# A change to a kernel

A Trainium2 kernel in raw Bass. Each change is traced through the code before it is run; then its result is given, and at the end why.

## The inputs

From the reference program:

~~~python
kernel_name = 'mk_decoder_postln_d1_seqx_r8_ee6d6b'
~~~

The reference program's inputs, by name, type and shape:

~~~text
x: float32 [2, 512, 128]
ctx_1024: float32 [2, 154, 128]
L0_attn_Wq: float32 [128, 128]
L0_attn_Wk: float32 [128, 128]
L0_attn_Wv: float32 [128, 128]
L0_attn_Wf: float32 [128, 16]
L0_attn_Wbet: float32 [128, 16]
L0_attn_Wo: float32 [128, 128]
L0_attn_delta: float32 [16]
L0_attn_lamb_params: float32 [128]
L0_attn_norm_weight: float32 [128]
L0_attn_gate_w1: float32 [128, 8]
L0_attn_gate_w2: float32 [8, 128]
L0_xattn_Wq: float32 [128, 128]
L0_xattn_bq: float32 [128]
L0_xattn_Wk: float32 [128, 128]
L0_xattn_bk: float32 [128]
L0_xattn_Wv: float32 [128, 128]
L0_xattn_bv: float32 [128]
L0_xattn_Wo: float32 [128, 128]
L0_xattn_bo: float32 [128]
L0_ffn_keys: float32 [16, 128]
L0_ffn_w1: float32 [16, 512, 128]
L0_ffn_b1: float32 [16, 512]
L0_ffn_w2: float32 [16, 128, 512]
L0_ffn_b2: float32 [16, 128]
L0_ffn_rw: float32 [16, 128]
L0_ffn_rb: float32 [16]
~~~

## The kernel

This version passes the check below. Parts that the changes do not touch are left out, as marked.

~~~python
from contextlib import ExitStack
import concourse.bass as bass
from concourse import mybir
F32 = mybir.dt.float32
F32R = mybir.dt.float32r
U32 = mybir.dt.uint32
ALU = mybir.AluOpType
ACT = mybir.ActivationFunctionType
AX = mybir.AxisListType
P = 128
B, S, D = 2, 512, 128
H, DH = 16, 8
TB = S // P
G = TB * H
C = 154
CR = C - P
NQ = H // 4
E, F = 16, 512
FC = F // P
TOPK = 4
LAMBDA_LOWER = 0.25
L2_EPS = 1e-6
NORM_EPS = 1e-5
SM_SCALE = DH ** -0.5
LNEXP = "natural_log_exp_and_others"
GELU_SET = "gelu_and_others"
def bc(ap, axis, n):
    v = ap.unsqueeze(axis)
    shape = list(v.shape)
    shape[axis] = n
    return v.broadcast_to(tuple(shape))
def decoder_layer(nc, xTok, xT, ctxT, wqkv, wsmall, gw2, wo, cols, rowsb, xw, keysrw, b2, w1T, w2T, b1T, consts, out):
    ctx = ExitStack()
    with ctx:
        def sb(name, shape, dt=F32):
            return ctx.enter_context(nc.sbuf_tensor(name, shape, dt))
        def sem(name):
            return ctx.enter_context(nc.semaphore(name))
        def f(ap):
            return ap.bitcast(F32)
        PS = ctx.enter_context(nc.psum_tensor("PS", [P, 8, 512], F32))
        epst = sb("epst", [P, 2])
        x_sb = sb("x_sb", [P, B, TB, D])
        xT_sb = sb("xT_sb", [P, B, S])
        ctxT_sb = sb("ctxT_sb", [P, B, C])
        wqkv_sb = sb("wqkv_sb", [P, 3, D])
# ... lines 47 to 57 left out
        rb_row = rows_sb[:, 3 * D:3 * D + E]
        ident = const_sb[:, 0:P]
        headones = const_sb[:, P:2 * P]
        sel = const_sb[:, 2 * P:2 * P + DH * P].rearrange("p (j n) -> p j n", j=DH)
# ... lines 62 to 76 left out
        KS = sb("KS", [P, B, NQ, 4, C], F32R)
# ... lines 78 to 91 left out
        M = sb("M", [P, DH, DH + 1, G])
        U = Akk[:].rearrange("p k (j g) -> p k j g", g=G)
# ... lines 94 to 108 left out
        QS = sb("QS", [P, NQ, S], F32R)
# ... lines 110 to 130 left out
        w1H = sb("w1H", [P, 2, F], F32R)
        w1L = sb("w1L", [P, 2, F], F32R)
        w1_sb = wrep[:, 0, :, :].rearrange("p j n -> p (j n)").rearrange("p (k n) -> p k n", k=2)
        w2_sb = wrep[:, 1, :, :].rearrange("p j n -> p (j n)").rearrange("p (k c n) -> p k c n", k=2, c=FC)
        b1_sb = sb("b1_sb", [P, 2, FC])
        fin = x_sb
        scratch = Pt[:].rearrange("p r s -> p (r s)")
        kx = scratch[:, 0:NQ * B * C].rearrange("p (q n) -> p q n", q=NQ)
        vx = scratch[:, NQ * B * C:NQ * B * C + 2 * B * D].rearrange("p (k b n) -> p k b n", k=2, b=B)
        kE = scratch[:, 4 * S - E:]
        scratch = Osb[:].rearrange("p q s -> p (q s)")
        kxS = scratch[:, 0:NQ * B * C].bitcast(F32R).rearrange("p (q n) -> p q n", q=NQ)
        ctxR = scratch[:, NQ * B * C:NQ * B * C + B * 4 * 32].rearrange("p (b a n) -> p b a n", b=B, a=4)
        softtmp = scratch[:, 4 * S - D:]
        names = """ld_first ld_attn ld_late kk_free pool_set wrepv_ready w3_ready ctxR_ready lamb_abs lamb_ln lamb_ready wrep_ready
        k_ready q_ready zb_ready zf_ready gh_ready g2_ready ksum_ready ksq_ready kcp_ready ghc_ready beta_ready
        f_ready gate_ready qsq_ready qcp_ready kinv_ready qinv_ready kvec_ready qss_ready qn_ready
        rep_ready rep_used eliminated zeros_ready kk_ready tr_ready m_ready solved qsT_ready okv_ready oT_ready og_ready
        ogsq_ready ogms_ready ogr_ready attn_ready attny_ready stats_ready rstd_ready x1_ready x1T_ready x1T_sb
        xq_ready qh_ready ql_ready ms_ready mx_ready nmx_ready nm_ready mh_ready qm_ready sc_ready p_ready pv_done
        ox_sb xt_ready on_ready onT_ready onT_sb xy_ready x2_ready x2T_ready x2H_ready x2L_ready lg_ready xsq_ready
        w4_diff w4_ready g_ready gT_ready gT_sb acc_in_ready acc_init keysq_ready key_ready kE_sb kx_ready kx_sb
        vx_ready vx_sb rc_ready ks_ready v_ready cE_ready kxS_ready pool_rows factor_row ws_ready gslot_ready
        dve_chain act_chain pool_chain h_ready gelu_ready y_ready acc_done out_done fin_ready"""
        s = {n: sem(n) for n in names.split()}
        ld_w1 = [sem(f"ld_w1_{i}") for i in range(2)]
        ld_w2 = [sem(f"ld_w2_{i}") for i in range(2)]
        ld_b1 = [sem(f"ld_b1_{i}") for i in range(2)]
        wh_ready = [sem(f"wh_ready_{i}") for i in range(2)]
        block = ctx.enter_context(nc.Block())
        N_FIRST, N_ATTN, N_LATE = 5, 12, 6
        FIRST = ["k", "q", "ksum", "zb", "zf", ("rep", 0), ("rep", 1), "gh", ("rep", 2), ("rep", 3), ("rep", 4), "g2",
                 ("rep", 5), ("rep", 6), ("rep", 7), ("rep", 8), ("rep", 9)]
        FRONT = (FIRST + [("tr", 0), ("tr", 1)]
                 + [item for m in range(2, 8) for item in (("rep", m + 8), ("tr", m))],
                 FIRST + [("tr", m) for m in range(4)] + [("rep", DH + 2), ("rep", DH + 3)]
                 + [("tr", m) for m in range(4, 8)] + [("rep", n) for n in range(DH + 4, 2 * DH)])
        def front_bank(b, item):
            return FRONT[b].index(item) % 4
        def front_read(item, b):
            if isinstance(item, tuple):
                kind, n = item
                return ("rep_used", 16 * b + n + 1) if kind == "rep" else ("m_ready", 8 * b + n + 1)
            return {"q": "qcp_ready", "k": "kcp_ready", "zb": "beta_ready", "zf": "f_ready", "ksum": "kinv_ready",
                    "gh": "ghc_ready", "g2": "gate_ready"}[item], b + 1
        def h_bank(b, n):
            return n % 2 if b == 0 else (0, 1, 6, 7)[n % 4]
        def y_bank(u):
            return 2 + u % 2
        TAIL = dict(solutions=21, head_outputs=22, head_squares=25, attn_projection=27, x1_rows=29,
                    x1_transposes=31, cross_queries=32, score_maxima=34, maxima=42, scores=44, head_rows=47,
                    norm_transposes=48, cross_projection=49, x2_rows=51, x2_transposes=53, logits=54,
                    weigh=55, gate_transposes=58, bias_rows=59)
        GATES_0 = 3
        POOL_ROW, POOL_COLUMNS = 5, 4
        def update_rows(engine, scratch, k, i0, i1, step, halves=(0, 1), signal="pool_rows"):
            ni, nj = i1 - i0, DH + 1 - i0
            upd = scratch[:, 0:ni * nj * G].rearrange("p (i j g) -> p i j g", i=ni, j=nj)
            if 0 in halves:
                step(engine.tensor_tensor(upd, bc(M[:, k, i0:i1, :], 2, nj), bc(U[:, k, i0 - 1:, :], 1, ni), ALU.mult))
            if 1 in halves:
                step(engine.tensor_tensor(M[:, i0:i1, i0:, :], M[:, i0:i1, i0:, :], upd, ALU.subtract), signal)
        @block.sync
        def _(sp):
            for n, (dst, src) in enumerate((
                    (wqkv_sb[:], wqkv), (xT_sb[:, 0], xT[:, 0]), (wsmall_sb[:], wsmall), (cols_sb[:], cols),
                    (const_sb[:, 0:2 * P], consts[:, 0:2 * P]), (gw2_sb[:], gw2), (rows_sb[:, 0:D], rowsb[0]),
                    (ctxT_sb[:], ctxT), (xT_sb[:, 1], xT[:, 1]), (const_sb[:, 2 * P:], consts[:, 2 * P:]),
                    (x_sb[:], xTok), (wo_sb[:], wo))):
                sp.dma_start(dst, src).then_inc(s["ld_first" if n < N_FIRST else "ld_attn"], 16)
            for dst, src in ((rows_sb[:, D:2 * D], rowsb[1]), (rows_sb[:, 2 * D:3 * D], rowsb[2]),
                             (rows_sb[:, 3 * D:], rowsb[3]), (xw_sb, xw), (keysrw_sb, keysrw), (b2_sb, b2)):
                sp.dma_start(dst[:], src).then_inc(s["ld_late"], 16)
            def of(t, e, names):
                return t[e] if isinstance(e, int) else t[bass.ds(e, 1)].rearrange(f"o p {names} -> (o p) {names}")
            def first_weights(k, e, done):
                sp.wait_ge(s["ws_ready"], done)
                sp.dma_start(w1_sb[:, k, :], of(w1T, e, "n")).then_inc(ld_w1[k], 16)
            def second_weights(k, e, done, gelus):
                sp.wait_ge(s["gelu_ready"], gelus)
                sp.dma_start(b1_sb[:, k, :], of(b1T, e, "n")).then_inc(ld_b1[k], 16)
                sp.wait_ge(s["y_ready"], done)
                sp.dma_start(w2_sb[:, k, :, :], of(w2T, e, "c n")).then_inc(ld_w2[k], 16)
            def loop_weights(b, i, k):
                second_weights(k, sp.snap(i * 2 + k), sp.snap(i * 2 + (E * b + k - 1)),
                               sp.snap(i * (2 * FC) + FC * (E * b + k - 1)))
                first_weights(k, sp.snap(i * 2 + (k + 2)), sp.snap(i * 2 + (E * b + k + 1)))
            sp.wait_ge(s["rep_used"], 24)
            for k in range(2):
                sp.dma_start(w1_sb[:, k, :], w1T[k]).then_inc(ld_w1[k], 16)
                sp.dma_start(b1_sb[:, k, :], b1T[k]).then_inc(ld_b1[k], 16)
            for k in range(2):
                first_weights(k, 2 + k, 1 + k)
            sp.wait_ge(s["rep_used"], 32)
            for k in range(2):
                sp.dma_start(w2_sb[:, k, :, :], w2T[k]).then_inc(ld_w2[k], 16)
            with sp.Fori(1, E // 2 - 1) as i:
                for k in range(2):
                    loop_weights(0, i, k)
            for k in range(2):
                second_weights(k, E - 2 + k, E - 3 + k, FC * (E - 3 + k))
                first_weights(k, k, E - 1 + k)
            with sp.Fori(0, E // 2 - 1) as i:
                for k in range(2):
                    loop_weights(1, i, k)
            for k in range(2):
                second_weights(k, E - 2 + k, 2 * E - 3 + k, FC * (2 * E - 3 + k))
            for b in range(B):
                sp.wait_ge(s["fin_ready"], TB * (b + 1))
                sp.dma_start(out[:, b], fin[:, b]).then_inc(s["out_done"], 16)
            sp.wait_ge(s["out_done"], 16 * B)
        @block.tensor
        def _(pe):
            mm = nc.tensor.matmul
            def inc(ins, name):
                ins.then_inc(s[name], 1)
            def front(b, item):
                n = FRONT[b].index(item)
                bank = n % 4
                before = FRONT[b][bank:n:4]
                if before:
                    name, value = front_read(before[-1], b)
                    pe.wait_ge(s[name], value)
                elif b:
                    name, value = front_read(FRONT[b - 1][bank::4][-1], b - 1)
                    pe.wait_ge(s[name], value)
                xt = xT_sb[:, b, :]
                o = PS[:, bank, :]
                if item == "q":
                    for t in range(TB):
                        last = mm(o[:, t * P:(t + 1) * P], xt[:, t * P:(t + 1) * P], wq, start=True, stop=True)
                    inc(last, "q_ready")
                elif item == "k":
                    inc(mm(o, wqkv_sb[:, 1, :], xt, start=True, stop=True), "k_ready")
                elif item == "zb":
                    inc(mm(o, wfb[:, 1, :], xt, start=True, stop=True), "zb_ready")
                elif item == "zf":
                    inc(mm(o, wfb[:, 0, :], xt, start=True, stop=True), "zf_ready")
                elif item == "ksum":
                    pe.wait_ge(s["ksq_ready"], b + 1)
                    inc(mm(o, headones, sq, start=True, stop=True), "ksum_ready")
                elif item == "gh":
                    inc(mm(o[0:DH, :], gw1, xt, start=True, stop=True), "gh_ready")
                elif item == "g2":
                    pe.wait_ge(s["ghc_ready"], b + 1)
                    inc(mm(o, gw2_sb[:], gateh, start=True, stop=True), "g2_ready")
                elif item[0] == "rep":
                    kv, j = divmod(item[1], DH)
                    if (b, item) == (0, ("rep", DH)):
                        pe.wait_ge(s["wrepv_ready"], 1)
                    inc(mm(o, wrep[:, kv, j, :], xt, start=True, stop=True), "rep_ready")
                else:
                    half, t = divmod(item[1], TB)
                    pe.wait_ge(s["kk_ready"], DH * b + 4 * (half + 1))
                    for jj in range(4):
                        last = nc.tensor.transpose(o[:, jj * P:(jj + 1) * P],
                                                   Akk[:, 4 * half + jj, t * P:(t + 1) * P], ident)
                    inc(last, "tr_ready")
            def solutions(b):
                pe.wait_ge(s["solved"], b + 1)
                for t in range(TB):
                    last = nc.tensor.transpose(PS[:, 4, t * P:(t + 1) * P], xsol[:, t * P:(t + 1) * P], ident)
                inc(last, "qsT_ready")
            def head_outputs(b, js):
                for j in js:
                    pe.wait_ge(s["okv_ready"], DH * b + j + 1)
                    last = mm(PS[:, 5, :], sel[:, j, :], Akv[:, j, :], start=(j == 0), stop=(j == DH - 1))
                if j == DH - 1:
                    inc(last, "oT_ready")
            def head_squares(b):
                pe.wait_ge(s["ogsq_ready"], b + 1)
                inc(mm(PS[:, 6, :], headones, osq[:], start=True, stop=True), "ogms_ready")
            def attn_projection(b):
                pe.wait_ge(s["attn_ready"], b + 1)
                for t in range(TB):
                    last = mm(PS[:, 7, t * P:(t + 1) * P], attn[:, t * P:(t + 1) * P], wo_sb[:],
                              start=True, stop=True)
                inc(last, "attny_ready")
            def x1_transposes(b):
                pe.wait_ge(s["x1_ready"], TB * (b + 1))
                for t in range(TB):
                    last = nc.tensor.transpose(PS[:, 4, t * P:(t + 1) * P], x1[:, t, :], ident)
                inc(last, "x1T_ready")
            def cross_queries(b):
                pe.wait_ge(s["x1T_sb"], b + 1)
                for qd in (1, 2, 3, 0):
                    inc(mm(PS[0:96, 4 + qd, :], w3[:, 0, qd, :, :].rearrange("p r n -> p (r n)"), x1T[:],
                           start=True, stop=True), "xq_ready")
            def score_maxima(b, ns):
                for n in ns:
                    t, qd = divmod(n, NQ)
                    if n < 2:
                        pe.wait_ge(s["ql_ready"], NQ * (b + 1))
                    else:
                        pe.wait_ge(s["mx_ready"], NQ * TB * b + n - 1)
                    for k in range(2):
                        last = mm(PS[:, 4 + 2 * (n % 2) + k, 0:2 * C], QS[0:96, qd, t * P:(t + 1) * P],
                                  KS[0:96, b, qd, 2 * k:2 * k + 2, :].rearrange("p h c -> p (h c)"),
                                  start=True, stop=True)
                    inc(last, "ms_ready")
            def maxima_transposes(b):
                pe.wait_ge(s["nmx_ready"], b + 1)
                for t in range(TB):
                    last = nc.tensor.transpose(PS[:, 4, t * P:(t + 1) * P], nmx[:, t, :], ident)
                inc(last, "nm_ready")
            def scores(b, i):
                qd, st = divmod(i, 5)
                if i < 2:
                    pe.wait_ge(s["qm_ready"], b + 1)
                else:
                    pe.wait_ge(s["p_ready"], 20 * b + i - 1)
                keys = Kr[:, b, qd, :, :].rearrange("p a n -> p (a n)") if st == 0 else KS[:, b, qd, st - 1, 0:P]
                inc(mm(PS[:, 6 + i % 2, :], keys, QS[:, qd, :], start=True, stop=True), "sc_ready")
            def values(b, i):
                qd, st = divmod(i, 5)
# ... lines 346 to 348 left out
                if st == 0:
                    last = mm(PS[:, 4 + qd % 2, :], Vr[:, b, qd, :, :].rearrange("p a n -> p (a n)"),
                              Pt[:, i % 4, :], start=True, stop=False, skip_group_check=True)
                else:
                    a = st - 1
                    last = mm(PS[32 * a:32 * a + 32, 4 + qd % 2, :], Vm[:, b, 4 * qd + a, :], Pt[:, i % 4, :],
                              start=False, stop=True, tile_position=(0, 32 * a), skip_group_check=True)
                inc(last, "pv_done")
            def cross_step(b, i):
                values(b, i)
                if i < 18:
                    scores(b, i + 2)
            def head_rows(b):
                for t in range(TB):
                    pe.wait_ge(s["ox_sb"], NQ * (b + 1))
                    for qd in range(NQ):
                        last = nc.tensor.transpose(PS[:, 4 + t, qd * P:(qd + 1) * P],
                                                   Osb[:, qd, t * P:(t + 1) * P], ident)
                    inc(last, "xt_ready")
            def norm_transposes(b):
                pe.wait_ge(s["on_ready"], b + 1)
                for t in range(TB):
                    last = nc.tensor.transpose(
                        PS[:, 4, t * P:(t + 1) * P],
                        On[:, t * H:(t + 1) * H, :].rearrange("p h k -> p (h k)"), ident)
                inc(last, "onT_ready")
            def cross_projection(b):
                pe.wait_ge(s["onT_sb"], b + 1)
                for t in range(TB):
                    last = mm(PS[:, 5, t * P:(t + 1) * P], OnT[:, t * P:(t + 1) * P], xwo, start=True, stop=True)
                inc(last, "xy_ready")
            def x2_transposes(b):
                pe.wait_ge(s["x2_ready"], TB * (b + 1))
                for t in range(TB):
                    last = nc.tensor.transpose(PS[:, 6, t * P:(t + 1) * P], x2[:, b, t, :], ident)
                inc(last, "x2T_ready")
            def logits(b):
                pe.wait_ge(s["rc_ready"], 1)
                pe.wait_ge(s["x2L_ready"], b + 1)
                for t in range(TB):
                    o, blk = PS[:, 7, t * E:(t + 1) * E], slice(t * P, (t + 1) * P)
                    mm(o, x2H[:, b, blk], rcH[:], start=True, stop=False)
                    mm(o, x2H[:, b, blk], rcL[:], start=False, stop=False)
                    last = mm(o, x2L[:, b, blk], rcH[:], start=False, stop=True)
                inc(last, "lg_ready")
            def gate_transposes(b):
                pe.wait_ge(s["g_ready"], b + 1)
                for t in range(TB):
                    last = nc.tensor.transpose(PS[0:E, 4, t * P:(t + 1) * P], gates[:, b * TB + t, :], ident)
                inc(last, "gT_ready")
            def bias_rows(b):
                pe.wait_ge(s["gT_sb"], b + 1)
                for t in range(TB):
                    last = mm(PS[:, 5, t * P:(t + 1) * P], gatesT[:, t * P:(t + 1) * P], b2_sb[:], start=True, stop=True)
                inc(last, "acc_in_ready")
            def setup():
                pe.wait_ge(s["ld_late"], 16 * N_LATE)
                pe.wait_ge(s["w3_ready"], 1)
                pe.wait_ge(s["keysq_ready"], 1)
                inc(mm(PS[:, 4, 0:E], onesq[:], keysq[:], start=True, stop=True), "key_ready")
                pe.wait_ge(s["ctxR_ready"], 1)
                for b in range(B):
                    mm(PS[:, 5, b * D:(b + 1) * D], ctxT_sb[:, b, 0:P], xwv, start=True, stop=True)
                    last = mm(PS[:, 5, (B + b) * D:(B + b + 1) * D], ctxR[:, b, :, :].rearrange("p a n -> p (a n)"),
                              xwv, start=True, stop=True)
                inc(last, "vx_ready")
                for qd in range(NQ):
                    if qd >= 2:
                        pe.wait_ge(s["kx_sb"], qd - 1)
                    inc(mm(PS[0:96, 6 + qd % 2, 0:B * C], w3[:, 1, qd, :, :].rearrange("p r n -> p (r n)"),
                           ctxT_sb[:].rearrange("p b c -> p (b c)"), start=True, stop=True), "kx_ready")
                pe.wait_ge(s["kE_sb"], 1)
                pe.wait_ge(s["kx_sb"], NQ)
            def up_chunk(b, u, c, r=0):
                k, n = u % 2, FC * u + c
                if c == 0:
                    pe.wait_ge(s["ws_ready"], r + (E * b + u + 1))
                if b == 0 and n >= 2 or b == 1 and n < 2:
                    pe.wait_ge(s["gelu_ready"], FC * E * b + n - 1)
                elif b == 1 and n >= 4:
                    pe.wait_ge(s["gelu_ready"], r * FC + (FC * E * b + n - 3))
                o, blk = PS[:, h_bank(b, n), :], slice(c * P, (c + 1) * P)
                mm(o, w1H[:, k, blk], x2H[:, b, :], start=True, stop=False)
                mm(o, w1H[:, k, blk], x2L[:, b, :], start=False, stop=False)
                inc(mm(o, w1L[:, k, blk], x2H[:, b, :], start=False, stop=True), "h_ready")
            def down_block(b, u, t, r=0):
                if t == 0:
                    pe.wait_ge(ld_w2[u % 2], r * 8 + 16 * ((E * b + u) // 2 + 1))
                    pe.wait_ge(s["gelu_ready"], r * FC + FC * (E * b + u + 1))
                    if E * b + u >= 2:
                        pe.wait_ge(s["acc_done"], r * TB + TB * (E * b + u - 1))
                for c in range(FC):
                    last = mm(PS[:, y_bank(u), t * P:(t + 1) * P], hid[:, u % 2, c, t * P:(t + 1) * P],
                              w2_sb[:, u % 2, c, :], start=(c == 0), stop=(c == FC - 1))
                if t == TB - 1:
                    inc(last, "y_ready")
            pe.wait_ge(s["zeros_ready"], 1)
            for _ in range(3):
                mm(PS[:, 7, :], zeros[:, 0:P], zeros, start=True, stop=True)
            pe.wait_ge(s["ld_first"], 16 * N_FIRST)
            pe.wait_ge(s["wrep_ready"], 1)
            for item in FRONT[0][:5]:
                front(0, item)
            pe.wait_ge(s["wrep_ready"], 2)
            for item in FRONT[0][5:11]:
                front(0, item)
            pe.wait_ge(s["ld_attn"], 16 * (N_ATTN - N_FIRST))
            for item in FRONT[0][11:]:
                front(0, item)
            setup()
            for item in ("k", "q", "ksum", "zb", "zf", "gh", "g2"):
                front(1, item)
            pe.wait_ge(s["eliminated"], 1)
            for n in range(3):
                front(1, ("rep", n))
            solutions(0)
            head_outputs(0, range(DH))
            front(1, ("rep", 3))
            head_squares(0)
            front(1, ("rep", 4))
            front(1, ("rep", 5))
            attn_projection(0)
            front(1, ("rep", 6))
            x1_transposes(0)
            cross_queries(0)
            front(1, ("rep", 7))
            front(1, ("rep", 8))
            front(1, ("tr", 0))
            pe.wait_ge(s["ks_ready"], 1)
            score_maxima(0, range(NQ * TB))
            maxima_transposes(0)
            front(1, ("rep", 9))
            front(1, ("rep", 10))
            pe.wait_ge(s["v_ready"], 1)
            early = {0: ("tr", 1), 1: ("tr", 2), 3: ("tr", 3), 5: ("rep", 11), 7: ("tr", 4),
                     8: ("tr", 5), 10: ("tr", 6), 11: ("tr", 7), 15: ("rep", 12), 17: ("rep", 13)}
            scores(0, 0)
            scores(0, 1)
            for i in range(20):
                cross_step(0, i)
                if i in early:
                    front(1, early[i])
            head_rows(0)
            norm_transposes(0)
            cross_projection(0)
            front(1, ("rep", 14))
            front(1, ("rep", 15))
            x2_transposes(0)
            logits(0)
            pe.wait_ge(s["rep_used"], 31)
            pe.wait_ge(s["m_ready"], 16)
            for c in range(FC):
                up_chunk(0, 0, c)
            pe.wait_ge(s["rep_used"], 32)
            tail = {TAIL["solutions"]: [solutions], TAIL["head_outputs"]: [lambda b: head_outputs(b, range(0, 4))],
                    TAIL["head_outputs"] + 1: [lambda b: head_outputs(b, range(4, DH))],
                    TAIL["head_squares"]: [head_squares], TAIL["attn_projection"]: [attn_projection],
                    TAIL["x1_transposes"]: [x1_transposes], TAIL["cross_queries"]: [cross_queries],
                    TAIL["maxima"]: [maxima_transposes], TAIL["head_rows"]: [head_rows],
                    TAIL["norm_transposes"]: [norm_transposes], TAIL["cross_projection"]: [cross_projection],
                    TAIL["x2_transposes"]: [x2_transposes], TAIL["logits"]: [logits],
                    TAIL["gate_transposes"]: [gate_transposes], TAIL["bias_rows"]: [bias_rows]}
            for q in range(E * FC):
                if q == GATES_0:
                    gate_transposes(0)
                if q == GATES_0 + 1:
                    bias_rows(0)
                u, c = divmod(q + FC, FC)
                if q == TAIL["scores"]:
                    scores(1, 0)
                    scores(1, 1)
                    down_block(0, u - 1, 0)
                    for i in range(20):
                        cross_step(1, i)
                        if i in (1, 11):
                            down_block(0, u - 1, 1 + i // 10)
                        if i in (4, 9):
                            up_chunk(0, u, i // 5)
                if not 0 <= q - TAIL["scores"] < 2:
                    up_chunk(*divmod(u, E), c)
                if q == TAIL["scores"]:
                    down_block(0, u - 1, 3)
                if not 0 <= q - TAIL["scores"] < FC:
                    down_block(0, u - 1, c)
                for part in tail.get(q, ()):
                    part(1)
                if 0 <= q - TAIL["score_maxima"] < 8:
                    score_maxima(1, range(2 * (q - TAIL["score_maxima"]), 2 * (q - TAIL["score_maxima"]) + 2))
            with pe.Fori(0, E - 2, 2) as r:
                for u in (0, 1):
                    for c in range(FC):
                        up_chunk(1, u + 1, c, r)
                        down_block(1, u, c, r)
            for c in range(FC):
                up_chunk(1, E - 1, c)
                down_block(1, E - 2, c)
            for t in range(TB):
                down_block(1, E - 1, t)
        @block.scalar
        def _(act):
            A = nc.scalar.activation
            count = {}
            def step(ins, name="act_chain"):
                ins.then_inc(s[name], 1)
                count[name] = count.get(name, 0) + 1
                act.wait_ge(s[name], count[name])
            def copy(dst, src, name):
                step(nc.scalar.copy(dst, src), name)
            def norm_tables(norm):
                nc.scalar.preload_act_table_set(LNEXP)
                norm(1)
            def rsqrt(dst, src, name, scale=1.0, eps=L2_EPS):
                step(A(dst, src, ACT.Ln, bias=epst[:, 0:1] if eps == L2_EPS else epst[:, 1:2], scale=scale))
                step(A(dst, dst, ACT.Exp, scale=-0.5), name)
            def query_norms(b):
                act.wait_ge(s["qss_ready"], b + 1)
                rsqrt(qinv[:], qss[:], "qinv_ready")
            def front(b):
                bank = {x: PS[:, front_bank(b, x), :] for x in FRONT[b]}
                act.wait_ge(s["k_ready"], b + 1)
                step(A(sq, bank["k"], ACT.Square), "ksq_ready")
                if b:
                    act.wait_ge(s["kk_free"], b)
                copy(kbeta, bank["k"], "kcp_ready")
                act.wait_ge(s["q_ready"], b + 1)
                step(A(qsq, bank["q"], ACT.Square), "qsq_ready")
                act.wait_ge(s["ksum_ready"], b + 1)
                rsqrt(kinv, bank["ksum"], "kinv_ready")
                copy(qtok, bank["q"], "qcp_ready")
                if b == 0:
                    query_norms(b)
                act.wait_ge(s["zb_ready"], b + 1)
                step(A(beta, bank["zb"], ACT.Sigmoid), "beta_ready")
                act.wait_ge(s["zf_ready"], b + 1)
                step(A(fgt[:], bank["zf"], ACT.Sigmoid, bias=delta_col), "f_ready")
                act.wait_ge(s["gh_ready"], b + 1)
                copy(gateh, bank["gh"][0:DH, :], "ghc_ready")
                act.wait_ge(s["g2_ready"], b + 1)
                step(A(gateT[:, b, :], bank["g2"], ACT.Sigmoid), "gate_ready")
                nc.scalar.preload_act_table_set(LNEXP)
            def states(b, ms):
                for m in ms:
                    half, t = divmod(m, TB)
                    act.wait_ge(s["tr_ready"], 2 * TB * b + m + 1)
                    copy(M[:, :, 4 * half:4 * half + 4, t * H:(t + 1) * H].rearrange("p i j h -> p j h i"),
                         PS[:, front_bank(b, ("tr", m)), :].rearrange("p (j h i) -> p j h i", j=4, h=H), "m_ready")
            def head_squares(b):
                act.wait_ge(s["og_ready"], b + 1)
                step(A(osq[:], og[:], ACT.Square), "ogsq_ready")
            def head_norms(b):
                act.wait_ge(s["ogms_ready"], b + 1)
                rsqrt(orr[:], PS[:, 6, :], "ogr_ready", scale=1.0 / DH, eps=NORM_EPS)
            def layer_rstd(n):
                act.wait_ge(s["stats_ready"], n)
                rsqrt(rstd[:], mv[:, :, 1], "rstd_ready", eps=NORM_EPS)
            def x1_columns(b):
                act.wait_ge(s["x1T_ready"], b + 1)
                copy(x1T[:], PS[:, 4, :], "x1T_sb")
            def cross_queries(b):
                for n, qd in enumerate((1, 2, 3, 0)):
                    act.wait_ge(s["xq_ready"], NQ * b + n + 1)
                    step(A(QS[0:96, qd, :], PS[0:96, 4 + qd, :], ACT.Identity, bias=cols_sb[0:96, 3 + qd:4 + qd]),
                         "qh_ready")
            def maxima(b):
                act.wait_ge(s["nm_ready"], b + 1)
                act.wait_ge(s["v_ready"], B)
                copy(mh[96:P, :], PS[96:P, 4, :], "mh_ready")
            def exps(b, i):
                act.wait_ge(s["sc_ready"], 20 * b + i + 1)
                if i >= 4:
                    act.wait_ge(s["pv_done"], 20 * b + i - 3)
                step(A(Pt[:, i % 4, :], PS[:, 6 + i % 2, :], ACT.Exp, scale=SM_SCALE), "p_ready")
            def norm_columns(b):
                act.wait_ge(s["onT_ready"], b + 1)
                copy(OnT[:], PS[:, 4, :], "onT_sb")
            def token_squares(b):
                act.wait_ge(s["x2_ready"], TB * (b + 1))
                for t in range(TB):
                    step(A(osq[:, t * P:(t + 1) * P], x2[:, b, t, :], ACT.Square, accum_out=xsq[:, t:t + 1]),
                         "xsq_ready")
            def x2_columns(b):
                act.wait_ge(s["x2T_ready"], b + 1)
                copy(x2H[:, b, :], PS[:, 6, :], "x2H_ready")
            def top_weights(b):
                act.wait_ge(s["w4_diff"], b + 1)
                step(A(w4[:], w4[:], ACT.Exp), "w4_ready")
            def gate_columns(b):
                act.wait_ge(s["gT_ready"], b + 1)
                copy(gatesT, PS[0:E, 4, :], "gT_sb")
# ... lines 638 to 648 left out
            act.wait_ge(s["ld_first"], 16 * N_FIRST)
            front(0)
            act.wait_ge(s["ld_attn"], 16 * (N_ATTN - N_FIRST))
            step(A(softtmp, lamb_row, ACT.Abs))
            step(A(softtmp, softtmp, ACT.Exp, scale=-1.0))
            step(A(softtmp, softtmp, ACT.Ln, bias=1.0), "lamb_ln")
            act.wait_ge(s["ld_late"], 16 * N_LATE)
            step(A(keysq[:], keysrw_sb[:, 0, :], ACT.Square), "keysq_ready")
            states(0, range(8))
            act.wait_ge(s["key_ready"], 1)
            copy(kE, PS[:, 4, 0:E], "kE_sb")
            act.wait_ge(s["vx_ready"], 1)
            copy(vx.rearrange("p k b n -> p (k b n)"), PS[:, 5, :], "vx_sb")
            for qd in range(NQ):
                act.wait_ge(s["kx_ready"], qd + 1)
                step(A(kx[0:96, qd, :], PS[0:96, 6 + qd % 2, 0:B * C], ACT.Identity,
                       bias=cols_sb[0:96, 3 + NQ + qd:4 + NQ + qd]), "kx_sb")
            front(1)
            act.wait_ge(s["kxS_ready"], 1)
            for b in range(B):
                for qd in range(NQ):
                    for a in range(4):
                        A(KS[:, b, qd, a, :], f(kxS[:, qd, b * C:(b + 1) * C]), ACT.Copy,
                          scale=hmask[:, qd, a:a + 1]).then_inc(s["act_chain"], 1)
                        count["act_chain"] += 1
                act.wait_ge(s["act_chain"], count["act_chain"])
                copy(Kr[:, b, :, :, 0:CR].rearrange("p q a n -> p (q a) n"),
                     f(KS[:, b, :, :, P:C]).rearrange("p q a n -> p (q a) n"), "ks_ready")
            query_norms(1)
            head_squares(0)
            head_norms(0)
            layer_rstd(1)
            x1_columns(0)
            cross_queries(0)
            states(1, range(1))
            maxima(0)
            for i in range(20):
                exps(0, i)
            norm_columns(0)
            layer_rstd(2)
            x2_columns(0)
            token_squares(0)
            top_weights(0)
            for c in range(FC):
                gelu_chunk(0, 0, c)
            tail = {TAIL["head_squares"] - 2: [head_squares], TAIL["head_squares"]: [lambda b: norm_tables(head_norms)],
                    TAIL["x1_rows"]: [lambda b: norm_tables(lambda b: layer_rstd(3))], TAIL["x1_transposes"]: [x1_columns],
                    TAIL["cross_queries"]: [cross_queries], TAIL["maxima"]: [maxima],
                    TAIL["norm_transposes"]: [norm_columns],
                    TAIL["x2_rows"]: [lambda b: norm_tables(lambda b: layer_rstd(4))], TAIL["x2_transposes"]: [x2_columns, token_squares],
                    TAIL["weigh"]: [top_weights], TAIL["gate_transposes"]: [gate_columns]}
            for q in range(E * FC):
                u, c = divmod(q + FC, FC)
                if q == GATES_0:
                    gate_columns(0)
                if q == TAIL["scores"]:
                    for i in range(20):
                        exps(1, i)
                gelu_chunk(*divmod(u, E), c)
                for part in tail.get(q, ()):
                    part(1)
            norm_tables(lambda b: layer_rstd(5))
            nc.scalar.preload_act_table_set(GELU_SET)
            with act.Fori(0, E - 2, 2) as r:
                for u in (1, 2):
                    for c in range(FC):
                        gelu_chunk(1, u, c, r)
# ... lines 716 to 722 left out
            def step(ins, name="pool_chain"):
                ins.then_inc(s[name], 1)
                count[name] = count.get(name, 0) + 1
                pool.wait_ge(s[name], count[name])
# ... lines 727 to 777 left out
                def chunks(w):
                    return w[:, k, :].rearrange("p (c n) -> p c n", c=FC)
# ... lines 780 to 791 left out
        def _(dve):
            V = nc.vector
            count = {}
            def step(ins, name="dve_chain"):
                ins.then_inc(s[name], 1)
                count[name] = count.get(name, 0) + 1
                dve.wait_ge(s[name], count[name])
            def emit(ins, name="dve_chain"):
                ins.then_inc(s[name], 1)
                count[name] = count.get(name, 0) + 1
            def tt(o, a, c, op, name="dve_chain"):
                step(V.tensor_tensor(o, a, c, op), name)
            def flat(ap):
                return ap.rearrange("p t d -> p (t d)")
            def layer_stats(src=res):
                for t in range(TB):
                    (step if t == TB - 1 else emit)(V.bn_stats(stats[:, t, :], src[:, t, :]))
                for t in range(TB):
                    last = V.bn_aggr(mv[:, t, :], stats[:, t, :])
                step(last, "stats_ready")
            def normalise(dst, signal, src=res):
                dve.wait_ge(s["rstd_ready"], count["stats_ready"])
                for t in range(TB):
                    (step if t == TB - 1 else emit)(
                        V.tensor_scalar(dst[:, t, :], src[:, t, :], mv[:, t, 0:1], rstd[:, t:t + 1],
                                        ALU.subtract, ALU.mult), signal)
# ... lines 818 to 827 left out
            def scan(b, n):
                j = n % DH
                dve.wait_ge(s["rep_ready"], 16 * b + n + 1)
                tt(prod, (kc if n < DH else kbeta)[:], PS[:, front_bank(b, ("rep", n)), :], ALU.mult, "rep_used")
                name = "kk_ready" if n < DH else "kk_free" if n == 2 * DH - 1 else "dve_chain"
                step(V.tensor_tensor_scan((Akk if n < DH else Akv)[:, j, :], fgt[:], prod, 0.0,
                                          ALU.mult, ALU.add), name)
            def state(b, m):
                half, t = divmod(m, TB)
                dve.wait_ge(s["tr_ready"], 2 * TB * b + m + 1)
                V.tensor_copy(M[:, :, 4 * half:4 * half + 4, t * H:(t + 1) * H].rearrange("p i j h -> p j h i"),
                              PS[:, front_bank(b, ("tr", m)), :].rearrange("p (j h i) -> p j h i", j=4, h=H)).then_inc(
                                  s["m_ready"], 1)
                dve.wait_ge(s["m_ready"], 2 * TB * b + m + 1)
            def right_sides(b):
                dve.wait_ge(s["qinv_ready"], b + 1)
                dve.wait_ge(s["qcp_ready"], b + 1)
                tt(M[:, :, DH, :].rearrange("p i g -> p g i"), qtok.rearrange("p (g i) -> p g i", i=DH),
                   bc(qinv[:], 2, DH), ALU.mult, "qn_ready")
            def diagonal(b):
                dve.wait_ge(s["m_ready"], 8 * (b + 1))
                dve.wait_ge(s["lamb_ready"], 1)
                Md = M[:].rearrange("p i j g -> p (i j) g")[:, 0:DH * (DH + 1):DH + 2, :].rearrange(
                    "p i (t h) -> p i t h", t=TB)
                tt(Md, Md, bc(lamb[:].rearrange("p (h i) -> p i h", h=H), 2, TB), ALU.add)
            def eliminate(b, k, parts=range(5)):
                n = DH - 1 - k
                if (b, k) == (0, POOL_COLUMNS):
                    dve.wait_ge(s["pool_rows"], POOL_COLUMNS)
                if 0 in parts:
                    step(V.reciprocal(rpiv[:], M[:, k, k, :]), "eliminated" if k == DH - 1 else "dve_chain")
                    tt(U[:, k, k:, :], M[:, k, k + 1:, :], bc(rpiv[:], 1, n + 1), ALU.mult,
                       "factor_row" if b == 0 and k < POOL_COLUMNS else "dve_chain")
                end = POOL_ROW if b == 0 and k < POOL_COLUMNS else DH
                cut = k + 1 + ((end - k - 1) // 2 if end - k - 1 >= 4 else end - k - 1)
                for part, i0, i1 in ((1, k + 1, cut), (3, cut, end)):
                    if i1 > i0:
                        update_rows(V, tmp[:], k, i0, i1, step, [p - part for p in parts], "dve_chain")
            def substitute(b):
                y = U[:, :, DH - 1, :]
                for j in range(DH - 1, 0, -1):
                    upd = tmp[:, 0:j * G].rearrange("p (i g) -> p i g", i=j)
                    tt(upd, U[:, 0:j, j - 1, :], bc(y[:, j, :], 1, j), ALU.mult)
                    tt(y[:, 0:j, :], y[:, 0:j, :], upd, ALU.subtract)
                step(V.tensor_copy(xsol[:].rearrange("p (g i) -> p i g", i=DH), y), "solved")
            def outputs(b):
                dve.wait_ge(s["qsT_ready"], b + 1)
                for j in range(DH):
                    emit(V.tensor_tensor(Akv[:, j, :], Akv[:, j, :], PS[:, 4, :], ALU.mult), "okv_ready")
            def gated(b):
                dve.wait_ge(s["oT_ready"], b + 1)
                dve.wait_ge(s["gate_ready"], b + 1)
                tt(og[:], PS[:, 5, :], gateT[:, b, :], ALU.mult, "og_ready")
            def head_normed(b):
                dve.wait_ge(s["ogr_ready"], b + 1)
                step(V.scalar_tensor_tensor(attn[:], og[:], normw_col, orr[:], ALU.mult, ALU.mult), "attn_ready")
            def attn_residual(b):
                dve.wait_ge(s["attny_ready"], b + 1)
                tt(flat(res[:]), flat(x_sb[:, b]), PS[:, 7, :], ALU.add)
                layer_stats()
            def x1_rows(b):
                normalise(x1, "x1_ready")
                tt(x1b, x1, bc(bo_row, 1, TB), ALU.add)
            def cross_queries(b):
                for n, qd in enumerate((1, 2, 3, 0)):
                    dve.wait_ge(s["qh_ready"], NQ * b + n + 1)
                    step(V.scalar_tensor_tensor(QS[64:96, qd, :], PS[64:96, 4 + qd, :], cols_sb[64:96, 3 + qd:4 + qd],
                                                f(QS[64:96, qd, :]), ALU.add, ALU.subtract), "ql_ready")
            def score_maxima(b, ns):
                for n in ns:
                    t, qd = divmod(n, NQ)
                    dve.wait_ge(s["ms_ready"], NQ * TB * b + n + 1)
                    k = 4 + 2 * (n % 2)
                    heads = nmx[:, t, 96 + 8 * qd:100 + 8 * qd].rearrange("p (k h) -> p k h", k=2)
                    tile = PS[:, k:k + 2, 0:2 * C].rearrange("p k (h c) -> p k h c", h=2)
                    (step if n == NQ * TB - 1 else emit)(
                        V.tensor_reduce(heads, tile, AX.X, ALU.max, negate=True), "mx_ready")
                if n < NQ * TB - 1:
                    return
                m = nmx[:, :, 96:].rearrange("p t (q n) -> p t q n", n=8)
                step(V.tensor_copy(m[:, :, :, 4:8], m[:, :, :, 0:4]), "nmx_ready")
            def maxima(b):
                dve.wait_ge(s["mh_ready"], b + 1)
                step(V.scalar_tensor_tensor(mh[96:P, :], f(mh[96:P, :]), lowneg_col[96:P], PS[96:P, 4, :],
                                            ALU.mult, ALU.add))
                step(V.tensor_copy(QS[96:P, :, :], bc(f(mh[96:P, :]), 1, NQ)), "qm_ready")
            def head_sums(b, qd):
                dve.wait_ge(s["pv_done"], 20 * b + 5 * (qd + 1))
                step(V.tensor_copy(Osb[:, qd, :], PS[:, 4 + qd % 2, :]), "ox_sb")
            def head_rows(b):
                dve.wait_ge(s["xt_ready"], TB * (b + 1))
                T = PS[:, 4:8, :].rearrange("p t (h w) -> p (t h) w", w=32)
                step(V.reciprocal(rden[:], T[:, :, DH]))
                tt(On, T[:, :, 0:DH], bc(rden[:], 2, DH), ALU.mult, "on_ready")
            def cross_residual(b):
                dve.wait_ge(s["xy_ready"], b + 1)
                tt(flat(res[:]), flat(x1b), PS[:, 5, :], ALU.add)
                layer_stats()
            def x2_rows(b):
                normalise(x2[:, b], "x2_ready")
            def x2_low(b):
                dve.wait_ge(s["x2H_ready"], b + 1)
                tt(x2L[:, b, :], PS[:, 6, :], f(x2H[:, b, :]), ALU.subtract, "x2L_ready")
# ... lines 931 to 951 left out
            def start_sums(b):
                dve.wait_ge(s["acc_in_ready"], b + 1)
                tt(flat(acc[:, b]), flat(x2[:, b]), PS[:, 5, :], ALU.add, "acc_init")
            def accumulate(b, u, gate, r=0):
                dve.wait_ge(s["y_ready"], r + (E * b + u + 1))
                for t in range(TB):
                    V.scalar_tensor_tensor(acc[:, b, t, :], PS[:, y_bank(u), t * P:(t + 1) * P],
                                           gate[:, t:t + 1], acc[:, b, t, :], ALU.mult, ALU.add).then_inc(
                                               s["acc_done"], 1)
# ... lines 961 to 963 left out
                 "wrep_ready")
            step(V.tensor_copy(wrep[:, 0, :, :].rearrange("p j (h i) -> p j h i", h=H),
                               bc(wqkv_sb[:, 1, :].rearrange("p (h j) -> p j h", h=H), 3, DH)), "wrep_ready")
            key_vectors(0)
            for n in range(DH):
                scan(0, n)
            right_sides(0)
            for n in range(DH, 2 * DH):
                scan(0, n)
            diagonal(0)
            for k in range(DH):
                eliminate(0, k)
            substitute(0)
            outputs(0)
            key_vectors(1)
            scan(1, 0)
            gated(0)
            scan(1, 1)
            scan(1, 2)
            head_normed(0)
            scan(1, 3)
            attn_residual(0)
            x1_rows(0)
            for n in range(4, 7):
                scan(1, n)
            cross_queries(0)
            score_maxima(0, range(NQ * TB))
            scan(1, 7)
            maxima(0)
            right_sides(1)
            scan(1, 8)
            scan(1, 9)
            state(1, 1)
            state(1, 2)
            head_sums(0, 0)
            scan(1, 10)
            state(1, 3)
            scan(1, 11)
            head_sums(0, 1)
            for m in range(4, 8):
                state(1, m)
            head_sums(0, 2)
            diagonal(1)
            eliminate(1, 0, (0, 1))
            head_sums(0, 3)
            scan(1, 12)
            head_rows(0)
            scan(1, 13)
            eliminate(1, 0, (2,))
            cross_residual(0)
            x2_rows(0)
            scan(1, 14)
            x2_low(0)
            scan(1, 15)
            eliminate(1, 0, (3,))
            choose(0)
            eliminate(1, 0, (4,))
            weigh(0)
            tail = {0: [lambda b: eliminate(b, 1), lambda b: start_sums(0)], 4: [lambda b: eliminate(b, 2)],
                    8: [lambda b: eliminate(b, 3), lambda b: eliminate(b, 4)],
                    12: [lambda b: eliminate(b, 5), lambda b: eliminate(b, 6), lambda b: eliminate(b, 7)]}
            tail |= {16: [substitute], TAIL["solutions"]: [outputs], TAIL["head_outputs"] + 1: [gated],
                    TAIL["head_squares"]: [head_normed], TAIL["attn_projection"]: [attn_residual],
                    TAIL["x1_rows"]: [x1_rows], TAIL["cross_queries"]: [cross_queries], TAIL["maxima"]: [maxima],
                    TAIL["head_rows"]: [head_rows], TAIL["cross_projection"]: [cross_residual],
                    TAIL["x2_rows"]: [x2_rows], TAIL["x2_transposes"]: [x2_low], TAIL["logits"]: [choose],
                    TAIL["weigh"]: [weigh], TAIL["bias_rows"]: [start_sums]}
            for q in range(E * FC):
                if q % FC == FC - 1:
                    if q >= FC:
                        dve.wait_ge(s["acc_done"], TB * (q // FC))
                    accumulate(0, q // FC, gates[:, 0:TB, q // FC])
                for part in tail.get(q, ()):
                    part(1)
                if 0 <= q - TAIL["score_maxima"] < 8:
                    score_maxima(1, range(2 * (q - TAIL["score_maxima"]), 2 * (q - TAIL["score_maxima"]) + 2))
                if q == TAIL["scores"]:
                    for qd in range(NQ):
                        head_sums(1, qd)
# ... lines 1043 to 1049 left out
            def output(b):
                dve.wait_ge(s["acc_done"], TB * E * (b + 1))
                layer_stats(acc[:, b])
                normalise(fin[:, b], "fin_ready", acc[:, b])
# ... lines 1054 to 1058 left out
_OUTS = [((B, S, D), "float32")]
def kernel(**inputs):
# ... lines 1061 to 1064 left out
    def w(name):
        return a["L0_" + name]
    def token_blocks(v):
        return v.reshape(B, TB, P, D).transpose(2, 0, 1, 3)
# ... lines 1069 to 1073 left out
    cols[0:96, 3:3 + NQ] = np.tile(w("xattn_bq").reshape(NQ, 32).T, (3, 1))
    cols[0:96, 3 + NQ:] = np.tile(w("xattn_bk").reshape(NQ, 32).T, (3, 1))
# ... lines 1076 to 1106 left out
    t = {k: nc.dram_tensor(f"in_{k}", v.shape, F32, kind="ExternalInput").ap() for k, v in arrays.items()}
    out = nc.dram_tensor("out", (B, S, D), F32, kind="ExternalOutput").ap()
# ... lines 1109 to 1114 left out
~~~

## The check

Each version is built for the chip and then run in the instruction-level simulator with its race detector on. The run must end, and the outputs must be finite and agree with the reference within bounds. A version can fail by a data race, a semaphore race, a deadlock, NaN or inf, wrong values, a read of memory that it has not written, or a refusal by the build. The simulator fills memory that was never written with NaN and refuses most reads of bytes that still belong to an earlier tile.

## Change 1, to the kernel above

~~~diff
--- before.py
+++ after.py
@@ -177,8 +177,8 @@
             return n % 2 if b == 0 else (0, 1, 6, 7)[n % 4]
         def y_bank(u):
             return 2 + u % 2
-        TAIL = dict(solutions=21, head_outputs=22, head_squares=25, attn_projection=27, x1_rows=29,
-                    x1_transposes=31, cross_queries=32, score_maxima=34, maxima=42, scores=44, head_rows=47,
+        TAIL = dict(solutions=22, head_outputs=23, head_squares=26, attn_projection=28, x1_rows=30,
+                    x1_transposes=32, cross_queries=32, score_maxima=34, maxima=42, scores=44, head_rows=47,
                     norm_transposes=48, cross_projection=49, x2_rows=51, x2_transposes=53, logits=54,
                     weigh=55, gate_transposes=58, bias_rows=59)
         GATES_0 = 3
~~~

### Trace

1. One hunk, in `TAIL`. `solutions` 21→22, `head_outputs` 22→23, `head_squares` 25→26, `attn_projection` 27→28, `x1_rows` 29→30, `x1_transposes` 31→32, `cross_queries` 32→33. `score_maxima=34`, `maxima=42` and later keys stay. Affected are, among others, batch-1 uses of PSUM banks 4–7 and `xsol`, `Akv`, `og`, `osq`, `attn`, `res`, `x1`, `x1T`, `QS`, plus the position of their waits on PE, ACT and DVE. No shape or count moves.

2. Could two dict keys now coincide, so that one part vanishes? PE keys: 22, 23, 24, 26, 28, 32, 33, 42, 47 and on. ACT: 24, 26, 30, 32, 33, 42 and on. DVE: 0, 4, 8, 12, 16, then 22, 24, 26, 28, 30, 33, 42 and on. All are distinct; the merge `tail |=` overwrites nothing.

3. MLP pacing. At trip q, `up_chunk` handles n=q+4 and waits `gelu_ready` ≥ n-1 = q+3, so ACT must have finished gelu of trip q-2. `down_block` with t=0 (q=4u) waits `gelu_ready` ≥ 4(u+1) = q+4, meaning ACT trip q-1, and `acc_done` ≥ 4(u-1), meaning DVE's accumulate at trip q-5. DVE accumulates at q%4==3 and needs PE's t=3 of that same trip.

4. Can trips 22–24 form a cycle? PE 22 issues `solutions(1)`, needing `solved` ≥ 2 from DVE 16. DVE 22 `outputs` needs `qsT_ready` from PE 22. DVE 23 accumulates u=5, needing PE 23's down block, which PE issues before `head_outputs`. PE 23 and 24 need `okv_ready` up to 16 from DVE 22. DVE 24 `gated` needs `oT_ready` from PE 24; ACT 24 `head_squares` needs `og_ready` from DVE 24. PE 24's own down block needs gelu of ACT 23 and accumulate of DVE 19, both earlier. Every edge runs forward.

5. Trips 25–28: PE 26 needs gelu of ACT 24, which ACT issues ahead of its tail, then `ogsq_ready` from ACT 24's tail. ACT 26 `head_norms` needs `ogms_ready` from PE 26; DVE 26 needs `ogr_ready` from ACT 26. PE 28 needs gelu 27, behind ACT 26's tail, whose source PE 26 is already issued, and accumulate at DVE 23, behind DVE 22 only. Its projection needs `attn_ready` from DVE 26. The chain resolves.

6. Trips 28–33: DVE 28 signals `stats_ready` 3 after PE 28; ACT 30 and then DVE 30 follow. PE 32's down block wants gelu 31 and accumulate 27, satisfied before its `x1_ready` ≥ 8 wait on DVE 30. ACT 32 copies bank 4; PE 33 waits `x1T_sb` ≥ 2; ACT 33 waits `xq_ready` 5..8; DVE 33 waits `qh_ready` 5..8. The gelu at ACT 33 needs only PE 33's up chunk, issued before the tail.

7. The narrowed gap: is `cross_queries` at 33 still ahead of score work at 34? PE 34 does `pe.wait_ge(s["ql_ready"], NQ * (b + 1))`, that is 8, reached only after DVE's four subtractions in trip 33. These follow ACT's QS writes through `qh_ready`. Banks 4–7 and QS[0:96] are therefore finished with before maxima matmuls overwrite or read them. PE 35 (n=2) wants `mx_ready` ≥ 17, produced by DVE 34. Ordered by semaphores, not by spacing.

8. Bank reuse elsewhere: PE 33 overwrites bank 5 (last read by `gated`), bank 6 (`head_norms`), bank 7 (`attn_residual`) and bank 4 (`x1_columns`); the `x1_ready`→`x1T_sb` chain follows each read. Concurrent MLP traffic uses h banks 0, 1 and y banks 2, 3; banks 6 and 7 serve up chunks only in batch 1, from q≥60. As the Trainium skill states, collisions go by bank and quadrant, so these are disjoint.

9. Does interleaving the open bank-5 group in `head_outputs` with other matmuls disturb it? The intervening `start=True` writes go to banks 0–3; the Trainium skill limits a first-matmul clear to its own bank.

10. `norm_tables` moves to trips 26 and 30. `gelu_chunk` is left out, as are Pool's lines; nothing printed ties either to the moved keys. Each Ln/Exp pair still runs directly after its preload.

11. Weighing: no certain fault emerges. The riskiest access is the first maxima matmul at trip 34 over banks 4–7 and QS, closed by the `ql_ready` ≥ 8 wait. The forecast is a pass.

Verdict before the run: it passes the check (chance of passing: 95 in 100).

### Result

The version deadlocked.

~~~text
DeadlockException: Deadlock detected!
simulate(): machine quiescent with 44 timeline(s) still parked — deadlock:
  core 0 I-1031: parked on SemWait { wait: SyncWait { sync_type: semaphore, id: 153, ant_name: Some("x1T_sb"), wait_mode: sem_ge_imm, wait_value: Some(2), wait_reg: None }, receive_overhead_ns: 29 }
  core 0 I-2075: parked on SemWait { wait: SyncWait { sync_type: semaphore, id: 154, ant_name: Some("xq_ready"), wait_mode: sem_ge_imm, wait_value: Some(5), wait_reg: None }, receive_overhead_ns: 8 }
[cut]
~~~

## Trying a fix

`PE` waits at `x1T_sb` ≥ 2 and `ACT` at `xq_ready` ≥ 5, both inside `cross_queries(1)`. The diff sets `x1_transposes=32` but leaves `cross_queries=32`; steps 1 and 2 of the trace misread the latter as 33. In each `tail` literal of `PE` and `ACT` the later equal key replaces the earlier, so `x1_transposes(1)` and `x1_columns(1)` vanish. `x1T_sb` stays at 1, `PE` issues no batch-1 query matmul, and `xq_ready` stays at 4. `DVE` has no `x1_transposes` entry. A repair must restore both parts ahead of the queries. Trip 33 is free in all three tables and precedes `score_maxima=34`, so moving `cross_queries` completes the one-trip shift. Merging lists would need edits in two engines. No other keys coincide, counting `head_outputs + 1` = 24 and `head_squares - 2` = 24 in separate tables.

~~~diff
--- before.py
+++ after.py
@@ -179,5 +179,5 @@
             return 2 + u % 2
         TAIL = dict(solutions=22, head_outputs=23, head_squares=26, attn_projection=28, x1_rows=30,
-                    x1_transposes=32, cross_queries=32, score_maxima=34, maxima=42, scores=44, head_rows=47,
+                    x1_transposes=32, cross_queries=33, score_maxima=34, maxima=42, scores=44, head_rows=47,
                     norm_transposes=48, cross_projection=49, x2_rows=51, x2_transposes=53, logits=54,
                     weigh=55, gate_transposes=58, bias_rows=59)
~~~

With distinct keys, `PE` 32 transposes, `ACT` 32 raises `x1T_sb` to 2, and trip 33 carries `xq_ready` to 8, then `qh_ready` and `ql_ready`. The maxima at 34 still wait for `ql_ready` ≥ 8, so the narrower gap stays ordered. Counts and storage are unchanged. The remaining risk is a dependence on the old positions in the left-out `Pool` or gelu lines; the printed waits all run forward, so a pass is very likely. Chance of passing: 96 in 100.

The patched version passed the check.

The run confirms the collision: one changed number, `cross_queries=33`, ends the deadlock, and the version passes the check, though it was not run on a chip. The patch cures the fault. It restores both dropped parts and keeps the whole one-trip shift. What it gives up is the one free trip between the queries and `score_maxima=34`. No other printed key needs mending.

## Why change 1 failed

The rule is Python's and comes from the code: a dict literal with a repeated key keeps only the last value. The same `tail` literals were protected before the change by `x1_transposes=31` differing from `cross_queries=32`. A chip would hang too (not run): the increments are absent from the program, and the Trainium skill's page on debugging hangs names unsatisfiable semaphore waits as a cause.

The trace in hindsight. Step 1 went wrong: it records "`cross_queries` 32→33", but the added line reads `x1_transposes=32, cross_queries=32`; `cross_queries` did not move. Its "No shape or count moves" fails as well: without the two dropped parts `x1T_ready` and `x1T_sb` are each raised once instead of twice. Step 2 asked the right question, whether two keys coincide, and answered "All are distinct" from that misread number. The real PE keys up to there are 22, 23, 24, 26, 28, 32, 32; ACT's are 24, 26, 30, 32, 32. Listing each engine's keys was the right check; with the true values it shows the collision inside the PE and ACT literals, before `tail |=` plays any part.

DVE's key is 32, not 33, and its own keys stay distinct. Step 6's "ACT 32 copies bank 4" and "PE 33 waits `x1T_sb` ≥ 2" are false of the changed version: the copy never runs and the wait comes at 32. The `x1_ready` ≥ 8 wait at PE 32 is never made, and the ACT and DVE waits placed at 33 also belong to 32. Step 7's "`cross_queries` at 33" and step 8's "PE 33 overwrites bank 5" and "`x1_ready`→`x1T_sb` chain" fall with them. They describe the patched version, where the key is 33.

Step 11's forecast of a pass, with the `ql_ready` wait at trip 34 as the riskiest point, was wrong: PE never gets past trip 32. The trip arithmetic of steps 3 to 5 recounts correctly.

To carry over. When schedule numbers serve as dict keys, copy each new value from the added line and list every engine's keys; two parts given one trip as separate entries in a literal leave only the last, and its predecessor's semaphore increments vanish.
